# Compressed interaction network over gathered embeddings, followed by a small MLP

A Trainium2 kernel in raw Bass, and a series of changes to it. Each change is traced through the code, then its result is given.

The kernel works through sixteen chunks of 512 columns, each split into four tiles, with one program per engine and semaphores as the only order between them. GpSimd gathers embedding rows into `emb`; the sync engine passes them through a DRAM scratch into `rot` and `spread`, from which the vector engine forms pair products and the tensor engine accumulates the first layer in `X1`. For the second layer the tensor engine writes ten column groups per tile into five rotating PSUM banks, and `OWNER` says whether the vector engine accumulates a group in `accd` or the scalar engine scales it into `prod` for GpSimd to add. The sum `x2` goes through `diag` into `G`, and after the last tile a third layer and an MLP reuse the buffers. Counts such as `y_done`, `acc_step`, `prod_ready`, `pool_step` and `rot_in` grow by a fixed amount per tile or chunk, so the waits on them are built from multiples of the tile or chunk index.

## The inputs

The reference program's inputs, by name, type and shape:

~~~text
dense_ctx: float32 [512, 16]
ids: int32 [512, 39]
tbl_0: float32 [125000, 16]
tbl_1: float32 [1250, 16]
tbl_2: float32 [1250, 16]
tbl_3: float32 [1000, 16]
tbl_4: float32 [1250, 16]
tbl_5: float32 [1250, 16]
tbl_6: float32 [1000, 16]
tbl_7: float32 [1250, 16]
tbl_8: float32 [12500, 16]
tbl_9: float32 [1250, 16]
tbl_10: float32 [1250, 16]
tbl_11: float32 [1000, 16]
tbl_12: float32 [1000, 16]
tbl_13: float32 [1250, 16]
tbl_14: float32 [125000, 16]
tbl_15: float32 [12500, 16]
tbl_16: float32 [125000, 16]
tbl_17: float32 [125000, 16]
tbl_18: float32 [1000, 16]
tbl_19: float32 [125000, 16]
tbl_20: float32 [12500, 16]
tbl_21: float32 [1000, 16]
tbl_22: float32 [12500, 16]
tbl_23: float32 [1000, 16]
tbl_24: float32 [125000, 16]
tbl_25: float32 [1250, 16]
tbl_26: float32 [125000, 16]
tbl_27: float32 [12500, 16]
tbl_28: float32 [12500, 16]
tbl_29: float32 [1000, 16]
tbl_30: float32 [1250, 16]
tbl_31: float32 [12500, 16]
tbl_32: float32 [12500, 16]
tbl_33: float32 [125000, 16]
tbl_34: float32 [1250, 16]
tbl_35: float32 [12500, 16]
tbl_36: float32 [12500, 16]
tbl_37: float32 [1250, 16]
tbl_38: float32 [1000, 16]
W_top1: float32 [400, 512]
b_top1: float32 [512]
W_top2: float32 [512, 256]
b_top2: float32 [256]
W_top3: float32 [256, 1]
L0_rec_f0: float32 [1521, 128]
L0_rec_f1: float32 [4992, 128]
L0_rec_f2: float32 [4992, 128]
~~~

## The kernel

This version passes the check below.

~~~python
from contextlib import ExitStack
import concourse.bass as bass
from concourse import mybir
B, F, D, M = 512, 39, 16, 128
FP = F + 1
TILE = 128
TB = TILE // D
TPC = 4
CHUNK = TPC * TILE
CB = CHUNK // D
GS = 3
GPC = -(-CB // GS)
EARLY = 6
GATHERS_AT = [range(6, 9), range(9, GPC), range(0, 3), range(3, 6)]
GROWS = GS * F
FULL = CB - (GS - 1) * GPC
NCH = B // CB
NT = NCH * TPC
SHIFTS = F // 2 + 1
SPT = 3
ZT = -(-SHIFTS // SPT)
ZROWS = [F * min(SPT, SHIFTS - SPT * t) for t in range(ZT)]
ZMAX = max(ZROWS)
NZ = 4
FG = 4
GROUPS = [list(range(f, min(f + FG, F))) for f in range(0, F, FG)]
NG = len(GROUPS)
OWNER = "DADADADADD"
DF = sum(len(g) for g, o in zip(GROUPS, OWNER) if o == "D")
AG = OWNER.count("A")
A_WIDTH = [len(g) * M for g, o in zip(GROUPS, OWNER) if o == "A"]
NY = 5
H1, H2 = 512, 256
KD = 16
LOADS = ZT + 1
PAIRS_AT = {(0, 0): 0, (0, 4): 1, (0, 6): 2, (0, 9): 3, (1, 4): 4, (1, 6): 5, (1, 9): 6}
WEIGH_AT = {(0, 6): 0, (0, 9): 1, (1, 2): 2, (1, 5): 3, (1, 9): 4, (2, 2): 5, (2, 5): 6}
TURN_AT = (2, 1)
def before(owner, g):
    mine = [GROUPS[i] for i in range(g) if OWNER[i] == owner]
    return len(mine), sum(len(x) for x in mine)
def tower_kernel(nc, args, out):
    fp32, f32r, i32 = mybir.dt.float32, mybir.dt.float32r, mybir.dt.int32
    ALU, ACT, AX = mybir.AluOpType, mybir.ActivationFunctionType, mybir.AxisListType
    ctx = ExitStack()
    with ctx:
        def sb(name, shape, dt=fp32):
            return ctx.enter_context(nc.sbuf_tensor(name, shape, dt))
        def ps(name, cols=512):
            return ctx.enter_context(nc.psum_tensor(name, [128, cols], fp32))
        def sem(name):
            return ctx.enter_context(nc.semaphore(name))
        ident = sb("ident", [128, 128])
        mask = sb("mask", [128, TB])
        base = sb("base", [GROWS, 1], i32)
        w0 = sb("w0", [ZMAX, ZT, M])
        w1h = sb("w1h", [128, F * M], f32r)
        w1l = sb("w1l", [128, F * M], f32r)
        w2 = sb("w2", [128, F, M])
        bias1 = sb("bias1", [128, H1 // 128])
        bias2 = sb("bias2", [128, H2 // 128])
        wt3 = sb("wt3", [128, H2 // 128])
        dense = sb("dense", [KD, B])
        ids_all = sb("ids_all", [GROWS, NCH, GPC], i32)
        rows_all = sb("rows_all", [GROWS, NCH, GPC], i32)
        rows_now = sb("rows_now", [GROWS, GPC], i32)
        emb = sb("emb", [GROWS, GPC, D])
        x0t = sb("x0t", [128, TPC, F])
        spread = sb("spread", [ZMAX, CHUNK])
        rot = sb("rot", [128, ZT, CHUNK])
        pairs = sb("pairs", [128, NZ, CHUNK])
        x1h = sb("x1h", [128, CHUNK], f32r)
        x1l = sb("x1l", [128, CHUNK], f32r)
        accd = sb("accd", [128, 2, 2, M])
        prod = sb("prod", [128, 2, AG, FG * M])
        sum4 = sb("sum4", [128, FG * M])
        sum2 = sb("sum2", [128, 2 * M])
        sum1 = sb("sum1", [128, 3, M])
        x2 = sb("x2", [128, 2, M])
        diag = sb("diag", [128, TPC, TB, FP])
        G = sb("G", [128, FP, B])
        out0 = sb("out0", [128, B])
        flat = G[:, :, :].rearrange("p f b -> p (f b)")
        w1raw = flat[:, 0:F * M]
        w0a = flat[0:ZMAX, F * M:F * M + ZT * M]
        w0b = flat[0:ZMAX, F * M + ZT * M:F * M + 2 * ZT * M]
        h1 = [rot[:, m, :] for m in range(H1 // 128)]
        wt1 = prod[:, :, :, :].rearrange("p a g n -> p (a g n)")[:, 0:4 * H1].rearrange("p (k n) -> p k n", k=4)
        wt2 = pairs[:, 0:2, :].rearrange("p a (k n) -> p (a k) n", n=H2)
        h2 = [pairs[:, 2 + m, :] for m in range(H2 // 128)]
        out2 = sum4
        y = spread[0:1, :]
        Y = [ps(f"Y{i}") for i in range(NY)]
        X1 = ps("X1")
        MISC = ps("MISC")
        XTB = ps("XTB")
        XT = XTB[:, 0:TPC * F].rearrange("p (k f) -> p k f", k=TPC)
        H2P = [Y[4], XTB]
        scratch_t = nc.dram_tensor("x0_scratch", (2 * F, CHUNK), fp32)
        scratch = scratch_t.ap()
        ids_in = sem("ids_in")
        const_in = sem("const_in")
        w0_in = sem("w0_in")
        w1_in = [sem(f"w1_in{i}") for i in range(2)]
        w2_in = sem("w2_in")
        mlp_in = sem("mlp_in")
        rows_ready = sem("rows_ready")
        rows_set = sem("rows_set")
        emb_in = sem("emb_in")
        scratch_in = sem("scratch_in")
        rot_in = sem("rot_in")
        w0_ready = sem("w0_ready")
        w1h_ready = sem("w1h_ready")
        w1l_ready = sem("w1l_ready")
        diag_clear = sem("diag_clear")
        pairs_ready = sem("pairs_ready")
        pairs_used = sem("pairs_used")
        xt_done = sem("xt_done")
        xt_ready = sem("xt_ready")
        diag_ready = sem("diag_ready")
        x1h_ready = sem("x1h_ready")
        x1l_ready = sem("x1l_ready")
        out0_ready = sem("out0_ready")
        y_done = sem("y_done")
        acc_step = sem("acc_step")
        prod_ready = sem("prod_ready")
        pool_step = sem("pool_step")
        g_done = sem("g_done")
        g_stored = sem("g_stored")
        out2_done = sem("out2_done")
        out2_ready = sem("out2_ready")
        h1_done = sem("h1_done")
        h1_act = sem("h1_act")
        h1_dve = sem("h1_dve")
        h2_done = sem("h2_done")
        h2_act = sem("h2_act")
        h2_dve = sem("h2_dve")
        y_sum = sem("y_sum")
        y_ready = sem("y_ready")
        stored = sem("stored")
        POOL_STEPS = AG + 3
        CONST_DMAS, MLP_DMAS = 2, 7
        def x2_count(t):
            return POOL_STEPS * t + POOL_STEPS
        def chunks(eng, body):
            body(0, first=True)
            with eng.Fori(1, NCH - 1) as c:
                body(c)
            body(NCH - 1, last=True)
        def group_cols(g):
            return slice(g * FG * M, min((g + 1) * FG, F) * M)
        block = ctx.enter_context(nc.Block())
        @block.sync
        def _(sp):
            def store_x0(c, before=None):
                sp.wait_ge(emb_in, c * (16 * GPC) + 16 * GPC)
                if before is not None:
                    sp.wait_ge(rot_in, before * (16 * LOADS) + 16 * LOADS)
                for s in range(GS):
                    n = GPC if s < GS - 1 else FULL
                    src = emb[s * F:(s + 1) * F, 0:n, :].rearrange("f i d -> f (i d)")
                    for copy in range(2):
                        sp.dma_start(scratch[copy * F:(copy + 1) * F, s * GPC * D:(s * GPC + n) * D],
                                     src).then_inc(scratch_in, 16)
            def load_x0(c, before=None):
                sp.wait_ge(scratch_in, c * (16 * 2 * GS) + 16 * 2 * GS)
                if before is not None:
                    sp.wait_ge(pairs_ready, before * ZT + ZT)
                for z in range(ZT):
                    sp.dma_start(rot[0:ZROWS[z], z, :],
                                 bass.AP(tensor=scratch_t, offset=SPT * z * CHUNK,
                                         ap=[[CHUNK, ZROWS[z] // F], [CHUNK, F], [1, CHUNK]])).then_inc(rot_in, 16)
                if before is not None:
                    sp.wait_ge(xt_done, c)
                sp.dma_start(spread[:, :], bass.AP(tensor=scratch_t, offset=0, ap=[[0, SPT], [CHUNK, F], [1, CHUNK]])
                             ).then_inc(rot_in, 16)
            sp.dma_start(ids_all[:, :, :].rearrange("p c i -> p (c i)"), args["ids"]).then_inc(ids_in, 16)
            sp.dma_start(base[:, :], args["base"]).then_inc(ids_in, 16)
            sp.dma_start(ident[:, :], args["c_ident"]).then_inc(const_in, 16)
            sp.dma_start(mask[:, :], args["c_mask"]).then_inc(const_in, 16)
            sp.dma_start(w0a, args["w0a"]).then_inc(w0_in, 16)
            sp.dma_start(w0b, args["w0b"]).then_inc(w0_in, 16)
            half = 5 * FG * M
            sp.dma_start(w1raw[:, 0:half], args["w1"][:, 0:half]).then_inc(w1_in[0], 16)
            sp.dma_start(w1raw[:, half:F * M], args["w1"][:, half:F * M]).then_inc(w1_in[1], 16)
            store_x0(0)
            load_x0(0)
            sp.dma_start(w2[:, :, :].rearrange("p f m -> p (f m)"), args["w2"]).then_inc(w2_in, 16)
            with sp.Fori(0, NCH - 1) as c:
                store_x0(c + 1, before=c)
                load_x0(c + 1, before=c)
            sp.dma_start(bias1[:, :], args["b1"]).then_inc(mlp_in, 16)
            sp.dma_start(bias2[:, :], args["b2"]).then_inc(mlp_in, 16)
            sp.dma_start(wt3[:, :], args["w3"]).then_inc(mlp_in, 16)
            sp.dma_start(dense[:, :], args["dense"]).then_inc(mlp_in, 16)
            sp.wait_ge(pool_step, POOL_STEPS * NT)
            w_top1 = args["W_top1"]
            sp.dma_start(wt1[:, 0:3, :], w_top1[0:3 * M, :].rearrange("(k p) n -> p k n", p=128)).then_inc(mlp_in, 16)
            sp.dma_start(wt1[0:KD, 3, :], w_top1[3 * M:3 * M + KD, :]).then_inc(mlp_in, 16)
            sp.dma_start(wt2, args["W_top2"].rearrange("(k p) n -> p k n", p=128)).then_inc(mlp_in, 16)
            sp.wait_ge(y_ready, 1)
            sp.dma_start(out.rearrange("b o -> o b"), y).then_inc(stored, 16)
            sp.wait_ge(stored, 16)
        @block.gpsimd
        def _(pool):
            def set_rows(c, first=False):
                if not first:
                    pool.wait_ge(emb_in, c * (16 * GPC))
                    pool.wait_ge(scratch_in, c * (16 * 2 * GS))
                nc.gpsimd.tensor_copy(rows_now[:, :], rows_all[:, bass.ds(c, 1), :].rearrange("p o i -> p (o i)")
                                      ).then_inc(rows_set, 1)
            def gather(i):
                n = GROWS if i < FULL else GROWS - F
                nc.gpsimd.indirect_dma_start(
                    out=emb[0:n, i, :], out_offset=None, in_=args["tables"],
                    in_offset=bass.IndirectOffsetOnAxis(ap=rows_now[0:n, i:i + 1], axis=0)).then_inc(emb_in, 16)
            def body(c, first=False, gathers=(True, True)):
                for k in range(TPC):
                    t = c * TPC + k
                    par = k % 2
                    fresh = first and k < 2
                    if k == 2 and gathers[1]:
                        set_rows(c + 3)
                        pool.wait_ge(rows_set, c + 4)
                    pool.wait_ge(prod_ready, t * AG + 2)
                    nc.gpsimd.tensor_tensor(sum4[:, :], prod[:, par, 0, :], prod[:, par, 1, :],
                                            ALU.add).then_inc(pool_step, 1)
                    if gathers[k // 2]:
                        for i in GATHERS_AT[k]:
                            gather(i)
                    for a in range(2, AG):
                        n = A_WIDTH[a]
                        pool.wait_ge(prod_ready, t * AG + a + 1)
                        pool.wait_ge(pool_step, t * POOL_STEPS + a - 1)
                        nc.gpsimd.tensor_tensor(sum4[:, 0:n], sum4[:, 0:n], prod[:, par, a, 0:n],
                                                ALU.add).then_inc(pool_step, 1)
                    pool.wait_ge(pool_step, t * POOL_STEPS + AG - 1)
                    nc.gpsimd.tensor_tensor(sum2[:, :], sum4[:, 0:2 * M], sum4[:, 2 * M:4 * M],
                                            ALU.add).then_inc(pool_step, 1)
                    pool.wait_ge(pool_step, t * POOL_STEPS + AG)
                    nc.gpsimd.tensor_tensor(sum1[:, 0, :], sum2[:, 0:M], sum2[:, M:2 * M],
                                            ALU.add).then_inc(pool_step, 1)
                    pool.wait_ge(acc_step, t * DF + DF)
                    nc.gpsimd.tensor_tensor(sum1[:, 1, :], accd[:, par, 0, :], accd[:, par, 1, :],
                                            ALU.add).then_inc(pool_step, 1)
                    pool.wait_ge(pool_step, t * POOL_STEPS + AG + 2)
                    if not fresh:
                        pool.wait_ge(g_done, t - 1)
                    nc.gpsimd.tensor_tensor(x2[:, par, :], sum1[:, 0, :], sum1[:, 1, :],
                                            ALU.add).then_inc(pool_step, 1)
            pool.wait_ge(ids_in, 32)
            nc.gpsimd.tensor_tensor(rows_all[:, :, :].rearrange("p c i -> p (c i)"),
                                    ids_all[:, :, :].rearrange("p c i -> p (c i)"),
                                    base[:, :].to_broadcast([GROWS, NCH * GPC]), ALU.add).then_inc(rows_ready, 1)
            pool.wait_ge(rows_ready, 1)
            for c in range(3):
                set_rows(c, first=c == 0)
                pool.wait_ge(rows_set, c + 1)
                for i in range(GPC if c < 2 else EARLY):
                    gather(i)
            body(0, first=True)
            with pool.Fori(1, NCH - 3) as c:
                body(c)
            body(NCH - 3, gathers=(True, False))
            with pool.Fori(NCH - 2, NCH) as c:
                body(c, gathers=(False, False))
        @block.scalar
        def _(act):
            def keep_xt(c, part):
                tiles = slice(0, TPC - 1) if part == 0 else slice(TPC - 1, TPC)
                act.wait_ge(xt_done, c + 1)
                nc.scalar.copy(x0t[:, tiles, :], XT[:, tiles, :]).then_inc(xt_ready, 1)
            def fill_diag(half):
                for b in range(half * TB // 2, (half + 1) * TB // 2):
                    rows = slice(b * D // 32 * 32, b * D // 32 * 32 + 32)
                    done = nc.scalar.activation(diag[rows, :, b, 0:F], XT[rows, :, :], ACT.Copy,
                                                scale=mask[rows, b:b + 1])
                if half:
                    done.then_inc(diag_ready, 1)
            def x1_high(c, part):
                cols = slice(0, CHUNK - TILE) if part == 0 else slice(CHUNK - TILE, CHUNK)
                act.wait_ge(pairs_used, c * ZT + ZT)
                if part == 1:
                    act.wait_ge(out0_ready, c + 1)
                nc.scalar.copy(x1h[:, cols], X1[:, cols]).then_inc(x1h_ready, 1)
            def store_g(t):
                act.wait_ge(g_done, t + 1)
                nc.scalar.copy(G[:, :, bass.ds(t * TB, TB)].rearrange("p f b -> p b f"),
                               MISC[:, 0:FP * TB].rearrange("p (b f) -> p b f", f=FP)).then_inc(g_stored, 1)
            def body(c, first=False, last=False):
                for k in range(TPC):
                    t = c * TPC + k
                    par = k % 2
                    if k == 0 and not first:
                        act.wait_ge(y_done, t * NG)
                        x1_high(c, 1)
                    if k == TPC - 1 and not last:
                        act.wait_ge(y_done, t * NG)
                        x1_high(c + 1, 0)
                    if not (first and k < 2):
                        store_g(t - 2)
                    for g in range(NG):
                        if OWNER[g] != "A":
                            continue
                        a = before("A", g)[0]
                        if a == 0:
                            act.wait_ge(xt_ready, c * 2 + (1 if k < TPC - 1 else 2))
                            if not (first and k < 2):
                                act.wait_ge(pool_step, x2_count(t - 2))
                        act.wait_ge(y_done, t * NG + g + 1)
                        for i, f in enumerate(GROUPS[g]):
                            done = nc.scalar.activation(
                                prod[:, par, a, i * M:(i + 1) * M], Y[(k * NG + g) % NY][:, i * M:(i + 1) * M],
                                ACT.Copy, scale=x0t[:, k, f:f + 1])
                        done.then_inc(prod_ready, 1)
                        if a == 0 and k == 0 and not first:
                            act.wait_ge(acc_step, t * DF)
                            act.wait_ge(prod_ready, t * AG)
                            keep_xt(c, 1)
                        if a < 2 and k == 1 and not first:
                            fill_diag(a)
                        if a == 1 and k == TPC - 1 and not last:
                            act.wait_ge(acc_step, t * DF)
                            act.wait_ge(prod_ready, t * AG)
                            keep_xt(c + 1, 0)
            for g in range(NG):
                act.wait_ge(w1_in[g // 5], 16)
                nc.scalar.copy(w1h[:, group_cols(g)], w1raw[:, group_cols(g)]).then_inc(w1h_ready, 1)
            keep_xt(0, 0)
            keep_xt(0, 1)
            act.wait_ge(diag_clear, 2)
            fill_diag(0)
            fill_diag(1)
            x1_high(0, 0)
            x1_high(0, 1)
            chunks(act, body)
            store_g(NT - 2)
            store_g(NT - 1)
            act.wait_ge(mlp_in, 16 * MLP_DMAS)
            for m in range(1, H1 // 128, 2):
                act.wait_ge(h1_done, m + 1)
                nc.scalar.activation(h1[m], Y[m][:, :], ACT.Relu, bias=bias1[:, m:m + 1]).then_inc(h1_act, 1)
            act.wait_ge(h2_done, 2)
            nc.scalar.activation(h2[1], H2P[1][:, :], ACT.Relu, bias=bias2[:, 1:2]).then_inc(h2_act, 1)
        @block.vector
        def _(dve):
            def form_pairs(c, z, first=False):
                rows = ZROWS[z]
                dve.wait_ge(rot_in, c * (16 * LOADS) + 16 * LOADS)
                if not first or z >= NZ:
                    dve.wait_ge(pairs_used, c * ZT + (z - NZ + 1))
                nc.vector.tensor_tensor(pairs[0:rows, z % NZ, :], rot[0:rows, z, :], spread[0:rows, :],
                                        ALU.mult).then_inc(pairs_ready, 1)
            def x1_low(c, part):
                cols = slice(0, CHUNK - TILE) if part == 0 else slice(CHUNK - TILE, CHUNK)
                dve.wait_ge(x1h_ready, c * 2 + part + 1)
                nc.vector.tensor_tensor(x1l[:, cols], X1[:, cols], x1h[:, cols].bitcast(fp32),
                                        ALU.subtract).then_inc(x1l_ready, 1)
            def sum_out0(c):
                nc.vector.tensor_reduce(out0[:, bass.ds(c * CB, CB)], X1[:, :].rearrange("p (b d) -> p b d", d=D),
                                        AX.X, ALU.add).then_inc(out0_ready, 1)
            def body(c, first=False, last=False):
                for k in range(TPC):
                    t = c * TPC + k
                    par = k % 2
                    dve.wait_ge(xt_ready, c * 2 + (1 if k < TPC - 1 else 2))
                    if not (first and k < 2):
                        dve.wait_ge(pool_step, x2_count(t - 2))
                    for g in range(NG):
                        if OWNER[g] != "D":
                            continue
                        n = before("D", g)[1]
                        dve.wait_ge(y_done, t * NG + g + 1)
                        for i, f in enumerate(GROUPS[g]):
                            acc = accd[:, par, (n + i) % 2, :]
                            src = Y[(k * NG + g) % NY][:, i * M:(i + 1) * M]
                            if n + i < 2:
                                nc.vector.tensor_scalar(acc, src, x0t[:, k, f:f + 1], None,
                                                        ALU.mult).then_inc(acc_step, 1)
                            else:
                                dve.wait_ge(acc_step, t * DF + n + i - 1)
                                nc.vector.scalar_tensor_tensor(
                                    out=acc, in0=src, scalar=x0t[:, k, f:f + 1], in1=acc,
                                    op0=ALU.mult, op1=ALU.add).then_inc(acc_step, 1)
                        if (k, g) == (0, 0) and not first:
                            x1_low(c, 1)
                        if (k, g) in PAIRS_AT and not last:
                            form_pairs(c + 1, PAIRS_AT[k, g])
                        if (k, g) == (TPC - 1, 2) and not last:
                            x1_low(c + 1, 0)
                        if (k, g) == (TPC - 1, 6) and not last:
                            sum_out0(c + 1)
            nc.vector.memset(diag[:, :, :, :], 0.0).then_inc(diag_clear, 1)
            dve.wait_ge(diag_clear, 1)
            dve.wait_ge(const_in, 16 * CONST_DMAS)
            nc.vector.tensor_copy(diag[:, :, :, F], mask[:, :].rearrange("p (o b) -> p o b", o=1)
                                  .to_broadcast([128, TPC, TB])).then_inc(diag_clear, 1)
            dve.wait_ge(w0_in, 32)
            nc.vector.tensor_tensor(w0[:, :, :].rearrange("p z m -> p (z m)"), w0a, w0b, ALU.add).then_inc(w0_ready, 1)
            for g in range(NG):
                dve.wait_ge(w1h_ready, g + 1)
                nc.vector.tensor_tensor(w1l[:, group_cols(g)], w1raw[:, group_cols(g)],
                                        w1h[:, group_cols(g)].bitcast(fp32), ALU.subtract).then_inc(w1l_ready, 1)
            for z in range(ZT):
                form_pairs(0, z, first=True)
            x1_low(0, 0)
            sum_out0(0)
            x1_low(0, 1)
            chunks(dve, body)
            dve.wait_ge(out2_done, 1)
            nc.vector.tensor_copy(out2[:, :], X1[:, :]).then_inc(out2_ready, 1)
            dve.wait_ge(mlp_in, 16 * MLP_DMAS)
            for m in range(0, H1 // 128, 2):
                dve.wait_ge(h1_done, m + 1)
                nc.vector.tensor_scalar(h1[m], Y[m][:, :], bias1[:, m:m + 1], 0.0, ALU.add,
                                        ALU.max).then_inc(h1_dve, 1)
            dve.wait_ge(h2_done, 1)
            nc.vector.tensor_scalar(h2[0], H2P[0][:, :], bias2[:, 0:1], 0.0, ALU.add, ALU.max).then_inc(h2_dve, 1)
            dve.wait_ge(y_sum, 1)
            nc.vector.tensor_copy(y, MISC[0:1, :]).then_inc(y_ready, 1)
        @block.tensor
        def _(pe):
            def weigh_pairs(c, z, first=False):
                pe.wait_ge(pairs_ready, c * ZT + z + 1)
                if z == 0 and not first:
                    pe.wait_ge(x1l_ready, c * 2)
                rows = ZROWS[z]
                nc.tensor.matmul(X1[:, :], w0[0:rows, z, :], pairs[0:rows, z % NZ, :],
                                 start=(z == 0), stop=(z == ZT - 1)).then_inc(pairs_used, 1)
            def await_x0(c, first=False):
                pe.wait_ge(rot_in, c * (16 * LOADS) + 16 * LOADS)
                if not first:
                    pe.wait_ge(diag_ready, c)
            def turn_x0():
                for k in range(TPC):
                    done = nc.tensor.transpose(XT[:, k, :], spread[0:F, k * TILE:(k + 1) * TILE], ident[0:F, 0:F])
                done.then_inc(xt_done, 1)
            def g_part(t, c, k, first=False):
                pe.wait_ge(pool_step, x2_count(t))
                pe.wait_ge(diag_ready, c + 1)
                if not first:
                    pe.wait_ge(g_stored, t)
                nc.tensor.matmul(MISC[:, 0:FP * TB], x2[:, k % 2, :], diag[:, k, :, :].rearrange("p b f -> p (b f)"),
                                 start=True, stop=True).then_inc(g_done, 1)
            def bank_free(c, k, g, first):
                q = k * NG + g - NY
                if q < 0 and first:
                    return
                t = c * TPC + (q // NG)
                gg = q % NG
                if OWNER[gg] == "D":
                    pe.wait_ge(acc_step, t * DF + (before("D", gg)[1] + len(GROUPS[gg])))
                else:
                    pe.wait_ge(prod_ready, t * AG + (before("A", gg)[0] + 1))
            def body(c, first=False, last=False):
                for k in range(TPC):
                    if k == 0:
                        pe.wait_ge(x1l_ready, c * 2 + 1)
                    if k == TPC - 1:
                        pe.wait_ge(x1l_ready, c * 2 + 2)
                    for g in range(NG):
                        if first and k == 0:
                            pe.wait_ge(w1l_ready, g + 1)
                        if (k, g) == TURN_AT and not last:
                            await_x0(c + 1)
                        bank_free(c, k, g, first)
                        out_y = Y[(k * NG + g) % NY][:, 0:len(GROUPS[g]) * M]
                        cols = group_cols(g)
                        here = slice(k * TILE, (k + 1) * TILE)
                        nc.tensor.matmul(out_y, x1h[:, here], w1h[:, cols], start=True, stop=False)
                        nc.tensor.matmul(out_y, x1h[:, here], w1l[:, cols], start=False, stop=False)
                        nc.tensor.matmul(out_y, x1l[:, here], w1h[:, cols], start=False,
                                         stop=True).then_inc(y_done, 1)
                        if (k, g) in WEIGH_AT and not last:
                            weigh_pairs(c + 1, WEIGH_AT[k, g])
                        if (k, g) == TURN_AT and not last:
                            turn_x0()
                        if g == 8 and not (first and k == 0):
                            if k == 0:
                                g_part(c * TPC - 1, c - 1, TPC - 1)
                            else:
                                g_part(c * TPC + k - 1, c, k - 1, first=first and k == 1)
            pe.wait_ge(const_in, 16 * CONST_DMAS)
            await_x0(0, first=True)
            turn_x0()
            pe.wait_ge(w0_ready, 1)
            for z in range(ZT):
                weigh_pairs(0, z, first=True)
            chunks(pe, body)
            g_part(NT - 1, NCH - 1, TPC - 1)
            pe.wait_ge(w2_in, 16)
            pe.wait_ge(g_stored, NT)
            for f in range(F):
                done = nc.tensor.matmul(X1[:, :], w2[:, f, :], G[:, f, :], start=(f == 0), stop=(f == F - 1))
            done.then_inc(out2_done, 1)
            pe.wait_ge(mlp_in, 16 * MLP_DMAS)
            for part, (rows, src) in enumerate([(M, out0[:, :]), (M, G[:, F, :]), (KD, dense[:, :]),
                                                (M, out2[:, :])]):
                if part == 3:
                    pe.wait_ge(out2_ready, 1)
                kt = [0, 1, 3, 2][part]
                for m in range(H1 // 128):
                    done = nc.tensor.matmul(Y[m][:, :], wt1[0:rows, kt, m * 128:(m + 1) * 128], src,
                                            start=(part == 0), stop=(part == 3))
                    if part == 3:
                        done.then_inc(h1_done, 1)
            for m in range(H2 // 128):
                for kt in range(H1 // 128):
                    if m == 0:
                        if kt % 2:
                            pe.wait_ge(h1_act, kt // 2 + 1)
                        else:
                            pe.wait_ge(h1_dve, kt // 2 + 1)
                    done = nc.tensor.matmul(H2P[m][:, :], wt2[:, kt, m * 128:(m + 1) * 128], h1[kt],
                                            start=(kt == 0), stop=(kt == H1 // 128 - 1))
                done.then_inc(h2_done, 1)
            pe.wait_ge(h2_dve, 1)
            nc.tensor.matmul(MISC[0:1, :], wt3[:, 0:1], h2[0], start=True, stop=False)
            pe.wait_ge(h2_act, 1)
            nc.tensor.matmul(MISC[0:1, :], wt3[:, 1:2], h2[1], start=False, stop=True).then_inc(y_sum, 1)
def constants(np, sizes):
    mask = np.zeros((128, TB), np.float32)
    mask[np.arange(128), np.arange(128) // D] = 1.0
    first = np.cumsum([0] + sizes[:-1]).astype(np.int32)
    return {"c_mask": mask, "c_ident": np.eye(128, dtype=np.float32), "base": np.tile(first, GS).reshape(GROWS, 1)}
def kernel(**inputs):
    import numpy as _np
    import concourse.bacc as _bacc
    from concourse import mybir as _mybir
    from concourse.bass_utils import run_bass_kernel_spmd as _run
    a = {k: _np.asarray(v) for k, v in inputs.items()}
    w0 = a["L0_rec_f0"].reshape(F, F, M)
    w0a = _np.zeros((ZMAX, ZT, M), _np.float32)
    w0b = _np.zeros((ZMAX, ZT, M), _np.float32)
    for s in range(SHIFTS):
        f = _np.arange(F)
        rows = (s % SPT) * F + f
        w0a[rows, s // SPT] = w0[f, (f + s) % F]
        if s:
            w0b[rows, s // SPT] = w0[(f + s) % F, f]
    ids = _np.zeros((GS, F, NCH, GPC), a["ids"].dtype)
    by_chunk = a["ids"].reshape(NCH, CB, F).transpose(2, 0, 1)
    for s in range(GS):
        part = by_chunk[:, :, s * GPC:(s + 1) * GPC]
        ids[s, :, :, 0:part.shape[2]] = part
    tables = [a[f"tbl_{f}"] for f in range(F)]
    arrays = {"tables": _np.concatenate(tables, axis=0)}
    arrays.update(constants(_np, [t.shape[0] for t in tables]))
    arrays.update({
        "ids": ids.reshape(GROWS, NCH * GPC),
        "w0a": w0a.reshape(ZMAX, ZT * M), "w0b": w0b.reshape(ZMAX, ZT * M),
        "w1": a["L0_rec_f1"].reshape(F, M, M).transpose(1, 0, 2).reshape(M, F * M),
        "w2": a["L0_rec_f2"].reshape(F, M, M).transpose(1, 0, 2).reshape(M, F * M),
        "W_top1": a["W_top1"], "W_top2": a["W_top2"],
        "b1": a["b_top1"].reshape(H1 // 128, 128).T, "b2": a["b_top2"].reshape(H2 // 128, 128).T,
        "w3": a["W_top3"].reshape(H2 // 128, 128).T, "dense": a["dense_ctx"].T,
    })
    nc = _bacc.Bacc("TRN2", target_bir_lowering=False, num_devices=1)
    placed, args = {}, {}
    for name, v in arrays.items():
        v = _np.ascontiguousarray(v)
        placed[f"in_{name}"] = v
        args[name] = nc.dram_tensor(f"in_{name}", v.shape, _mybir.dt.from_np(v.dtype), kind="ExternalInput").ap()
    out = nc.dram_tensor("out_y", (B, 1), _mybir.dt.float32, kind="ExternalOutput").ap()
    tower_kernel(nc, args, out)
    r = _run(nc, [placed], core_ids=[0])
    return r.results[0]["out_y"]
~~~

## The check

Each version is built for the chip and then run in the instruction-level simulator with its race detector on. The run must end, and the outputs must be finite and agree with the reference within bounds. A version can fail by a data race (a PSUM bank conflict among them), a semaphore race, a deadlock, NaN or inf, wrong values, a read of memory that it has not written, or a refusal by the build. The simulator fills memory that was never written with NaN and refuses most reads of bytes that still belong to an earlier tile.

## Change 1, to the kernel above

~~~diff
--- before.py
+++ after.py
@@ -10,8 +10,6 @@
 CB = CHUNK // D
 GS = 3
 GPC = -(-CB // GS)
-EARLY = 6
-GATHERS_AT = [range(6, 9), range(9, GPC), range(0, 3), range(3, 6)]
 GROWS = GS * F
 FULL = CB - (GS - 1) * GPC
 NCH = B // CB
@@ -25,7 +23,7 @@
 FG = 4
 GROUPS = [list(range(f, min(f + FG, F))) for f in range(0, F, FG)]
 NG = len(GROUPS)
-OWNER = "DADADADADD"
+OWNER = "DADDADDADD"
 DF = sum(len(g) for g, o in zip(GROUPS, OWNER) if o == "D")
 AG = OWNER.count("A")
 A_WIDTH = [len(g) * M for g, o in zip(GROUPS, OWNER) if o == "A"]
@@ -33,9 +31,8 @@
 H1, H2 = 512, 256
 KD = 16
 LOADS = ZT + 1
-PAIRS_AT = {(0, 0): 0, (0, 4): 1, (0, 6): 2, (0, 9): 3, (1, 4): 4, (1, 6): 5, (1, 9): 6}
+PAIRS_AT = {(0, 0): 0, (0, 3): 1, (0, 6): 2, (0, 9): 3, (1, 3): 4, (1, 6): 5, (1, 9): 6}
 WEIGH_AT = {(0, 6): 0, (0, 9): 1, (1, 2): 2, (1, 5): 3, (1, 9): 4, (2, 2): 5, (2, 5): 6}
-TURN_AT = (2, 1)
 def before(owner, g):
     mine = [GROUPS[i] for i in range(g) if OWNER[i] == owner]
     return len(mine), sum(len(x) for x in mine)
@@ -163,17 +160,17 @@
                         sp.dma_start(scratch[copy * F:(copy + 1) * F, s * GPC * D:(s * GPC + n) * D],
                                      src).then_inc(scratch_in, 16)
             def load_x0(c, before=None):
+                if before is not None:
+                    sp.wait_ge(xt_done, before + 1)
                 sp.wait_ge(scratch_in, c * (16 * 2 * GS) + 16 * 2 * GS)
                 if before is not None:
                     sp.wait_ge(pairs_ready, before * ZT + ZT)
+                sp.dma_start(spread[:, :], bass.AP(tensor=scratch_t, offset=0, ap=[[0, SPT], [CHUNK, F], [1, CHUNK]])
+                             ).then_inc(rot_in, 16)
                 for z in range(ZT):
                     sp.dma_start(rot[0:ZROWS[z], z, :],
                                  bass.AP(tensor=scratch_t, offset=SPT * z * CHUNK,
                                          ap=[[CHUNK, ZROWS[z] // F], [CHUNK, F], [1, CHUNK]])).then_inc(rot_in, 16)
-                if before is not None:
-                    sp.wait_ge(xt_done, c)
-                sp.dma_start(spread[:, :], bass.AP(tensor=scratch_t, offset=0, ap=[[0, SPT], [CHUNK, F], [1, CHUNK]])
-                             ).then_inc(rot_in, 16)
             sp.dma_start(ids_all[:, :, :].rearrange("p c i -> p (c i)"), args["ids"]).then_inc(ids_in, 16)
             sp.dma_start(base[:, :], args["base"]).then_inc(ids_in, 16)
             sp.dma_start(ident[:, :], args["c_ident"]).then_inc(const_in, 16)
@@ -214,19 +211,20 @@
                 nc.gpsimd.indirect_dma_start(
                     out=emb[0:n, i, :], out_offset=None, in_=args["tables"],
                     in_offset=bass.IndirectOffsetOnAxis(ap=rows_now[0:n, i:i + 1], axis=0)).then_inc(emb_in, 16)
-            def body(c, first=False, gathers=(True, True)):
+            def body(c, first=False, gathers=True):
                 for k in range(TPC):
                     t = c * TPC + k
                     par = k % 2
                     fresh = first and k < 2
-                    if k == 2 and gathers[1]:
-                        set_rows(c + 3)
-                        pool.wait_ge(rows_set, c + 4)
+                    if gathers:
+                        if k == 0:
+                            set_rows(c + 2)
+                            pool.wait_ge(rows_set, c + 3)
                     pool.wait_ge(prod_ready, t * AG + 2)
                     nc.gpsimd.tensor_tensor(sum4[:, :], prod[:, par, 0, :], prod[:, par, 1, :],
                                             ALU.add).then_inc(pool_step, 1)
-                    if gathers[k // 2]:
-                        for i in GATHERS_AT[k]:
+                    if gathers:
+                        for i in range(k * GPC // TPC, (k + 1) * GPC // TPC):
                             gather(i)
                     for a in range(2, AG):
                         n = A_WIDTH[a]
@@ -253,17 +251,16 @@
                                     ids_all[:, :, :].rearrange("p c i -> p (c i)"),
                                     base[:, :].to_broadcast([GROWS, NCH * GPC]), ALU.add).then_inc(rows_ready, 1)
             pool.wait_ge(rows_ready, 1)
-            for c in range(3):
+            for c in range(2):
                 set_rows(c, first=c == 0)
                 pool.wait_ge(rows_set, c + 1)
-                for i in range(GPC if c < 2 else EARLY):
+                for i in range(GPC):
                     gather(i)
             body(0, first=True)
-            with pool.Fori(1, NCH - 3) as c:
+            with pool.Fori(1, NCH - 2) as c:
                 body(c)
-            body(NCH - 3, gathers=(True, False))
             with pool.Fori(NCH - 2, NCH) as c:
-                body(c, gathers=(False, False))
+                body(c, gathers=False)
         @block.scalar
         def _(act):
             def keep_xt(c, part):
@@ -321,7 +318,6 @@
                             fill_diag(a)
                         if a == 1 and k == TPC - 1 and not last:
                             act.wait_ge(acc_step, t * DF)
-                            act.wait_ge(prod_ready, t * AG)
                             keep_xt(c + 1, 0)
             for g in range(NG):
                 act.wait_ge(w1_in[g // 5], 16)
@@ -388,7 +384,7 @@
                             form_pairs(c + 1, PAIRS_AT[k, g])
                         if (k, g) == (TPC - 1, 2) and not last:
                             x1_low(c + 1, 0)
-                        if (k, g) == (TPC - 1, 6) and not last:
+                        if (k, g) == (TPC - 1, 5) and not last:
                             sum_out0(c + 1)
             nc.vector.memset(diag[:, :, :, :], 0.0).then_inc(diag_clear, 1)
             dve.wait_ge(diag_clear, 1)
@@ -461,7 +457,7 @@
                     for g in range(NG):
                         if first and k == 0:
                             pe.wait_ge(w1l_ready, g + 1)
-                        if (k, g) == TURN_AT and not last:
+                        if (k, g) == (2, 7) and not last:
                             await_x0(c + 1)
                         bank_free(c, k, g, first)
                         out_y = Y[(k * NG + g) % NY][:, 0:len(GROUPS[g]) * M]
@@ -473,7 +469,7 @@
                                          stop=True).then_inc(y_done, 1)
                         if (k, g) in WEIGH_AT and not last:
                             weigh_pairs(c + 1, WEIGH_AT[k, g])
-                        if (k, g) == TURN_AT and not last:
+                        if (k, g) == (2, 7) and not last:
                             turn_x0()
                         if g == 8 and not (first and k == 0):
                             if k == 0:
~~~

The change gives seven groups to the vector engine, gathers two chunks ahead, loads `spread` before `rot`, shifts several schedule points and drops a `prod_ready` wait. Two things are to be checked: whether the scalar engine's reads of `x0t` are ordered before `keep_xt(c + 1, 0)` overwrites those tiles, and whether `emb` and `rows_now` are rewritten only after their earlier contents have been used.

`keep_xt(c + 1, 0)` writes `x0t` tiles 0 to 2 in tile k = 3, after scalar group a = 1, which is now g = 4. The scalar engine last reads those tiles in group 7 of k = 2, whose increment brings `prod_ready` to `t * AG`, with AG = 3. Before the matmuls of (3, 2), `bank_free` has q = 32 - 5 = 27, group 7 of k = 2, so the tensor engine waits for exactly that count. The scalar engine's wait for `y_done` at `t * NG + 5` includes (3, 2), so its own reads are finished. `acc_step` at `t * DF`, 27 a tile, covers the vector reads.

`set_rows(c + 2)` waits for `emb_in` at (c + 2) * 176, so the eleven gathers of every earlier chunk have used `rows_now`, and for `scratch_in` at (c + 2) * 96, so six stores a chunk have read `emb`. The per-tile ranges 0–2, 2–5, 5–8 and 8–11 issue each gather once. The prologue serves chunks 0 and 1, and bodies 0 to 13 serve chunks 2 to 15. The `spread` load, now ahead of `rot`, still follows `pairs_ready` and `xt_done` for the chunk before, so both of its readers are done.

Verdict: it passes the check.

Result: the version passed the check.

## Change 2, on top of change 1

~~~diff
--- before.py
+++ after.py
@@ -318,6 +318,7 @@
                             fill_diag(a)
                         if a == 1 and k == TPC - 1 and not last:
                             act.wait_ge(acc_step, t * DF)
+                            act.wait_ge(prod_ready, t * AG)
                             keep_xt(c + 1, 0)
             for g in range(NG):
                 act.wait_ge(w1_in[g // 5], 16)
@@ -384,7 +385,7 @@
                             form_pairs(c + 1, PAIRS_AT[k, g])
                         if (k, g) == (TPC - 1, 2) and not last:
                             x1_low(c + 1, 0)
-                        if (k, g) == (TPC - 1, 5) and not last:
+                        if (k, g) == (TPC - 1, 6) and not last:
                             sum_out0(c + 1)
             nc.vector.memset(diag[:, :, :, :], 0.0).then_inc(diag_clear, 1)
             dve.wait_ge(diag_clear, 1)
~~~

The change adds a `prod_ready` wait before `keep_xt(c + 1, 0)` and moves `sum_out0(c + 1)` from group 5 to group 6 of the last tile. Two things are to be checked: whether the count `t * AG` is always reached without help from what follows the wait, and whether `sum_out0` reads `X1` after its last `weigh_pairs` and before the next chunk overwrites it.

In the version it starts from, AG is 3 and the scalar engine increments `prod_ready` once for each of groups 1, 4 and 7. The count `t * AG` is complete when group 7 of tile t - 1 ends. All those activations stand before the new wait in the scalar engine's own program, and a program that has reached the wait has already passed their waits and issued them. Nothing after the wait contributes to the count, so it cannot block for good.

Group 6 is marked "D" in `OWNER`, so the moved `sum_out0(c + 1)` is issued at (3, 6). Earlier, at (3, 2), `x1_low(c + 1, 0)` waited for `x1h_ready`, and `x1_high(c + 1, 0)` behind it waited for `pairs_used` at (c + 1) * 7 + 7. All seven `weigh_pairs` matmuls have therefore finished in `X1`. The next writer, `weigh_pairs(c + 2, 0)`, waits for `x1l_ready` at (c + 2) * 2. That needs `x1_low(c + 1, 1)`, which needs `x1_high(c + 1, 1)`, which waits for `out0_ready` at c + 2, the increment of this very reduction.

Verdict: it passes the check.

Result: the version passed the check.

## Change 3, to the kernel above

~~~diff
--- before.py
+++ after.py
@@ -35,6 +35,7 @@
 LOADS = ZT + 1
 PAIRS_AT = {(0, 0): 0, (0, 4): 1, (0, 6): 2, (0, 9): 3, (1, 4): 4, (1, 6): 5, (1, 9): 6}
 WEIGH_AT = {(0, 6): 0, (0, 9): 1, (1, 2): 2, (1, 5): 3, (1, 9): 4, (2, 2): 5, (2, 5): 6}
+MERGE_AT = 4, 6
 TURN_AT = (2, 1)
 def before(owner, g):
     mine = [GROUPS[i] for i in range(g) if OWNER[i] == owner]
@@ -75,7 +76,7 @@
         prod = sb("prod", [128, 2, AG, FG * M])
         sum4 = sb("sum4", [128, FG * M])
         sum2 = sb("sum2", [128, 2 * M])
-        sum1 = sb("sum1", [128, 3, M])
+        sum1 = sb("sum1", [128, 2, M])
         x2 = sb("x2", [128, 2, M])
         diag = sb("diag", [128, TPC, TB, FP])
         G = sb("G", [128, FP, B])
@@ -125,6 +126,8 @@
         acc_step = sem("acc_step")
         prod_ready = sem("prod_ready")
         pool_step = sem("pool_step")
+        pair_summed = sem("pair_summed")
+        x2_ready = sem("x2_ready")
         g_done = sem("g_done")
         g_stored = sem("g_stored")
         out2_done = sem("out2_done")
@@ -138,9 +141,9 @@
         y_sum = sem("y_sum")
         y_ready = sem("y_ready")
         stored = sem("stored")
-        POOL_STEPS = AG + 3
+        POOL_STEPS = AG + 1
         CONST_DMAS, MLP_DMAS = 2, 7
-        def x2_count(t):
+        def summed(t):
             return POOL_STEPS * t + POOL_STEPS
         def chunks(eng, body):
             body(0, first=True)
@@ -193,7 +196,7 @@
             sp.dma_start(bias2[:, :], args["b2"]).then_inc(mlp_in, 16)
             sp.dma_start(wt3[:, :], args["w3"]).then_inc(mlp_in, 16)
             sp.dma_start(dense[:, :], args["dense"]).then_inc(mlp_in, 16)
-            sp.wait_ge(pool_step, POOL_STEPS * NT)
+            sp.wait_ge(x2_ready, NT)
             w_top1 = args["W_top1"]
             sp.dma_start(wt1[:, 0:3, :], w_top1[0:3 * M, :].rearrange("(k p) n -> p k n", p=128)).then_inc(mlp_in, 16)
             sp.dma_start(wt1[0:KD, 3, :], w_top1[3 * M:3 * M + KD, :]).then_inc(mlp_in, 16)
@@ -238,15 +241,9 @@
                     nc.gpsimd.tensor_tensor(sum2[:, :], sum4[:, 0:2 * M], sum4[:, 2 * M:4 * M],
                                             ALU.add).then_inc(pool_step, 1)
                     pool.wait_ge(pool_step, t * POOL_STEPS + AG)
-                    nc.gpsimd.tensor_tensor(sum1[:, 0, :], sum2[:, 0:M], sum2[:, M:2 * M],
-                                            ALU.add).then_inc(pool_step, 1)
-                    pool.wait_ge(acc_step, t * DF + DF)
-                    nc.gpsimd.tensor_tensor(sum1[:, 1, :], accd[:, par, 0, :], accd[:, par, 1, :],
-                                            ALU.add).then_inc(pool_step, 1)
-                    pool.wait_ge(pool_step, t * POOL_STEPS + AG + 2)
                     if not fresh:
-                        pool.wait_ge(g_done, t - 1)
-                    nc.gpsimd.tensor_tensor(x2[:, par, :], sum1[:, 0, :], sum1[:, 1, :],
+                        pool.wait_ge(x2_ready, t - 1)
+                    nc.gpsimd.tensor_tensor(sum1[:, par, :], sum2[:, 0:M], sum2[:, M:2 * M],
                                             ALU.add).then_inc(pool_step, 1)
             pool.wait_ge(ids_in, 32)
             nc.gpsimd.tensor_tensor(rows_all[:, :, :].rearrange("p c i -> p (c i)"),
@@ -306,7 +303,7 @@
                         if a == 0:
                             act.wait_ge(xt_ready, c * 2 + (1 if k < TPC - 1 else 2))
                             if not (first and k < 2):
-                                act.wait_ge(pool_step, x2_count(t - 2))
+                                act.wait_ge(pool_step, summed(t - 2))
                         act.wait_ge(y_done, t * NG + g + 1)
                         for i, f in enumerate(GROUPS[g]):
                             done = nc.scalar.activation(
@@ -359,13 +356,24 @@
             def sum_out0(c):
                 nc.vector.tensor_reduce(out0[:, bass.ds(c * CB, CB)], X1[:, :].rearrange("p (b d) -> p b d", d=D),
                                         AX.X, ALU.add).then_inc(out0_ready, 1)
+            def merge_own(t, par):
+                dve.wait_ge(acc_step, t * DF + DF)
+                nc.vector.tensor_tensor(accd[:, par, 0, :], accd[:, par, 0, :], accd[:, par, 1, :],
+                                        ALU.add).then_inc(pair_summed, 1)
+            def merge_x2(t, par, fresh=False):
+                dve.wait_ge(pair_summed, t + 1)
+                dve.wait_ge(pool_step, summed(t))
+                if not fresh:
+                    dve.wait_ge(g_done, t - 1)
+                nc.vector.tensor_tensor(x2[:, par, :], accd[:, par, 0, :], sum1[:, par, :],
+                                        ALU.add).then_inc(x2_ready, 1)
             def body(c, first=False, last=False):
                 for k in range(TPC):
                     t = c * TPC + k
                     par = k % 2
                     dve.wait_ge(xt_ready, c * 2 + (1 if k < TPC - 1 else 2))
                     if not (first and k < 2):
-                        dve.wait_ge(pool_step, x2_count(t - 2))
+                        dve.wait_ge(x2_ready, t - 1)
                     for g in range(NG):
                         if OWNER[g] != "D":
                             continue
@@ -382,6 +390,10 @@
                                 nc.vector.scalar_tensor_tensor(
                                     out=acc, in0=src, scalar=x0t[:, k, f:f + 1], in1=acc,
                                     op0=ALU.mult, op1=ALU.add).then_inc(acc_step, 1)
+                        if g == MERGE_AT[0] and not (first and k == 0):
+                            merge_own(t - 1, 1 - par)
+                        if g == MERGE_AT[1] and not (first and k == 0):
+                            merge_x2(t - 1, 1 - par, fresh=first and k < 3)
                         if (k, g) == (0, 0) and not first:
                             x1_low(c, 1)
                         if (k, g) in PAIRS_AT and not last:
@@ -407,6 +419,8 @@
             sum_out0(0)
             x1_low(0, 1)
             chunks(dve, body)
+            merge_own(NT - 1, (NT - 1) % 2)
+            merge_x2(NT - 1, (NT - 1) % 2)
             dve.wait_ge(out2_done, 1)
             nc.vector.tensor_copy(out2[:, :], X1[:, :]).then_inc(out2_ready, 1)
             dve.wait_ge(mlp_in, 16 * MLP_DMAS)
@@ -436,7 +450,7 @@
                     done = nc.tensor.transpose(XT[:, k, :], spread[0:F, k * TILE:(k + 1) * TILE], ident[0:F, 0:F])
                 done.then_inc(xt_done, 1)
             def g_part(t, c, k, first=False):
-                pe.wait_ge(pool_step, x2_count(t))
+                pe.wait_ge(x2_ready, t + 1)
                 pe.wait_ge(diag_ready, c + 1)
                 if not first:
                     pe.wait_ge(g_stored, t)
~~~

The change moves the last two additions of each tile from GpSimd to the vector engine, as `merge_own` and `merge_x2`, with new semaphores `pair_summed` and `x2_ready`. Two things are to be checked: whether `accd`, `sum1` and `x2` are each reused only after the reader two tiles back has finished, and whether the waits among `pool_step`, `x2_ready` and `g_done` form no cycle.

The vector engine starts tile t with `dve.wait_ge(x2_ready, t - 1)`, so `merge_x2(t - 2)` is done, and it had waited for `pair_summed` at t - 1. Both halves of `accd[:, par]` are free. GpSimd writes `sum1[:, par, :]` after `x2_ready` at t - 1, when `merge_x2(t - 2)` has read it. `merge_x2(t)` writes `x2[:, par, :]` after `g_done` at t - 1, when `g_part` of tile t - 2 has read it; the exempt tiles 0 and 1 have no earlier reader. GpSimd takes 1 + 2 + 1 + 1 = 5 steps a tile, equal to `POOL_STEPS`.

Groups 4 and 6 belong to the vector engine, so both merges of tile t - 1 are issued in tile t. `merge_x2(t - 1)` needs GpSimd's tile t - 1, whose `x2_ready` wait is t - 2, met by a merge in vector tile t - 2. Its `g_done` wait is also t - 2, met by `g_part(t - 3)` in tensor tile t - 2. `g_part(t - 1)` comes after group 8 of tile t, beyond the matmuls of groups 4 and 6 that the vector engine needs. Each wait points to earlier work, so no circle closes.

Verdict: it passes the check.

Result: the version passed the check.

## Change 4, on top of change 1

~~~diff
--- before.py
+++ after.py
@@ -312,7 +312,6 @@
                         done.then_inc(prod_ready, 1)
                         if a == 0 and k == 0 and not first:
                             act.wait_ge(acc_step, t * DF)
-                            act.wait_ge(prod_ready, t * AG)
                             keep_xt(c, 1)
                         if a < 2 and k == 1 and not first:
                             fill_diag(a)
~~~

The change removes the scalar engine's wait on `prod_ready` before `keep_xt(c, 1)` and keeps the wait on `acc_step`. Two things are to be checked: whether the scalar engine's reads of the last `x0t` tile in the previous chunk are ordered before `keep_xt(c, 1)` overwrites it, and whether `acc_step` at `t * DF` covers every vector-engine read of that tile.

Tile 3 of `x0t` is the `scale` of scalar groups 1, 4 and 7 in tile t - 1, and `keep_xt(c, 1)` rewrites it in tile t, k = 0, after group 1. With AG = 3, group 7 brings `prod_ready` to `t * AG`. No remaining wait that the write rests on asks for that. `y_done` at `t * NG + 2` rests on `bank_free` for (0, 1), where q = -4 gives group 6, a vector group. The tensor engine's latest `prod_ready` wait, before (3, 9), has q = 34: group 4, count `(t - 1) * AG + 2`. The `pool_step` wait reaches only tile t - 2.

`acc_step` counts one for each vector read, and `t * DF` with DF = 27 covers all those of tile t - 1. It says nothing of scalar reads. At t = 4 the read with f = 28, first of group 7, is therefore unordered against the write of `x0t`, a data race. The Trainium skill's ScalarE page lets neighbouring ACTIVATEs overlap by about 93 ns, and four activations stand between, so harm on a chip is unlikely; the check's rule is broken.

Verdict: it fails with a data race.

Result: the version failed with a data race.

~~~text
RaceCondition: Single-core race (core 0)
WRITE(x0t) without proper synchronization with prior op READ(x0t) which is Activation instruction #71, but this WRITE is only synchronized with Activation instructions through #70.
Prior Instruction I-769 : ACT Activation wait:S[y_done]>=38 out=[dt.float32@prod_set+2560:[[3072, 128], [1, 128]]] in=[dt.float32@Y2_set:[[512, 128], [1, 128]], 0, dt.float32@x0t_set+145:[[156, 128], [1, 1]], 0] func=ActivationFunctionType.Copy 
Current Instruction I-825 : ACT TensorCopy wait:S[xt_done]>=R[Activation_tmp_788] out=[dt.float32@x0t_set+117:[[156, 128], [1, 39]]] in=[dt.float32@XTB_set+117:[[512, 128], [1, 39]]]  update:S[xt_ready]++1
~~~

## Change 5, on top of change 1

~~~diff
--- before.py
+++ after.py
@@ -149,22 +149,21 @@
         block = ctx.enter_context(nc.Block())
         @block.sync
         def _(sp):
-            def store_x0(c, before=None):
-                sp.wait_ge(emb_in, c * (16 * GPC) + 16 * GPC)
-                if before is not None:
-                    sp.wait_ge(rot_in, before * (16 * LOADS) + 16 * LOADS)
+            def store_x0(gathered, loaded):
+                sp.wait_ge(emb_in, gathered)
+                if loaded is not None:
+                    sp.wait_ge(rot_in, loaded)
                 for s in range(GS):
                     n = GPC if s < GS - 1 else FULL
                     src = emb[s * F:(s + 1) * F, 0:n, :].rearrange("f i d -> f (i d)")
                     for copy in range(2):
                         sp.dma_start(scratch[copy * F:(copy + 1) * F, s * GPC * D:(s * GPC + n) * D],
                                      src).then_inc(scratch_in, 16)
-            def load_x0(c, before=None):
-                if before is not None:
-                    sp.wait_ge(xt_done, before + 1)
-                sp.wait_ge(scratch_in, c * (16 * 2 * GS) + 16 * 2 * GS)
-                if before is not None:
-                    sp.wait_ge(pairs_ready, before * ZT + ZT)
+            def load_x0(written, paired, turned):
+                sp.wait_ge(scratch_in, written)
+                if paired is not None:
+                    sp.wait_ge(pairs_ready, paired)
+                    sp.wait_ge(xt_done, turned)
                 sp.dma_start(spread[:, :], bass.AP(tensor=scratch_t, offset=0, ap=[[0, SPT], [CHUNK, F], [1, CHUNK]])
                              ).then_inc(rot_in, 16)
                 for z in range(ZT):
@@ -180,12 +179,16 @@
             half = 5 * FG * M
             sp.dma_start(w1raw[:, 0:half], args["w1"][:, 0:half]).then_inc(w1_in[0], 16)
             sp.dma_start(w1raw[:, half:F * M], args["w1"][:, half:F * M]).then_inc(w1_in[1], 16)
-            store_x0(0)
-            load_x0(0)
+            store_x0(16 * GPC, None)
+            load_x0(16 * 2 * GS, None, None)
             sp.dma_start(w2[:, :, :].rearrange("p f m -> p (f m)"), args["w2"]).then_inc(w2_in, 16)
-            with sp.Fori(0, NCH - 1) as c:
-                store_x0(c + 1, before=c)
-                load_x0(c + 1, before=c)
+            with sp.Fori(1, NCH) as c:
+                gathered = sp.snap(c * (16 * GPC) + 16 * GPC)
+                loaded = sp.snap(c * (16 * LOADS))
+                written = sp.snap(c * (16 * 2 * GS) + 16 * 2 * GS)
+                paired = sp.snap(c * ZT)
+                store_x0(gathered, loaded)
+                load_x0(written, paired, c)
             sp.dma_start(bias1[:, :], args["b1"]).then_inc(mlp_in, 16)
             sp.dma_start(bias2[:, :], args["b2"]).then_inc(mlp_in, 16)
             sp.dma_start(wt3[:, :], args["w3"]).then_inc(mlp_in, 16)
@@ -312,12 +315,12 @@
                         done.then_inc(prod_ready, 1)
                         if a == 0 and k == 0 and not first:
                             act.wait_ge(acc_step, t * DF)
-                            act.wait_ge(prod_ready, t * AG)
                             keep_xt(c, 1)
                         if a < 2 and k == 1 and not first:
                             fill_diag(a)
                         if a == 1 and k == TPC - 1 and not last:
                             act.wait_ge(acc_step, t * DF)
+                            act.wait_ge(prod_ready, t * AG)
                             keep_xt(c + 1, 0)
             for g in range(NG):
                 act.wait_ge(w1_in[g // 5], 16)
~~~

The change passes `store_x0` and `load_x0` thresholds computed with `sp.snap`, and moves the `prod_ready` wait from before `keep_xt(c, 1)` to before `keep_xt(c + 1, 0)`. Two things are to be checked: whether the snapped thresholds equal the earlier counts in every pass of `sp.Fori(1, NCH)`, and whether all reads of the last `x0t` tile are ordered before `keep_xt(c, 1)` writes it.

For loop index c from 1 to 15 the snapped values are c * 176 + 176 for `emb_in`, c * 128 for `rot_in`, c * 96 + 96 for `scratch_in` and c * 7 for `pairs_ready`, with `xt_done` at c. The version it starts from ran 0 to 14 with c + 1 and `before=c`, which gives the same numbers over fifteen passes. The wait on `xt_done` still stands before the `spread` DMA. This place holds.

`keep_xt(c, 1)` writes `x0t` tile 3 in tile t, k = 0. The scalar engine read that tile in groups 1, 4 and 7 of tile t - 1; at t = 4 those reads bring `prod_ready` to 10, 11 and 12. The added wait sits in tile 3 after group 4 and asks for 3 * 3 = 9, tiles 0 to 2 only. `y_done` at 42 rests on `bank_free` for (0, 1), group 6, a vector group, and the tensor engine's latest `prod_ready` wait was 11. `acc_step` counts vector work.

No wait that the write rests on asks for 12, so the reads of group 7 race with the write. Four activations stand between them in ScalarE's strict FIFO queue, so harm on a chip is unlikely; the check's rule is broken.

Verdict: it fails with a data race.

Result: the version failed with a data race.

~~~text
RaceCondition: Single-core race (core 0)
WRITE(x0t) without proper synchronization with prior op READ(x0t) which is Activation instruction #71, but this WRITE is only synchronized with Activation instructions through #70.
Prior Instruction I-764 : ACT Activation wait:S[y_done]>=38 out=[dt.float32@prod_set+2560:[[3072, 128], [1, 128]]] in=[dt.float32@Y2_set:[[512, 128], [1, 128]], 0, dt.float32@x0t_set+145:[[156, 128], [1, 1]], 0] func=ActivationFunctionType.Copy 
Current Instruction I-820 : ACT TensorCopy wait:S[xt_done]>=R[Activation_tmp_783] out=[dt.float32@x0t_set+117:[[156, 128], [1, 39]]] in=[dt.float32@XTB_set+117:[[512, 128], [1, 39]]]  update:S[xt_ready]++1
~~~

## Change 6, on top of change 1

~~~diff
--- before.py
+++ after.py
@@ -149,22 +149,21 @@
         block = ctx.enter_context(nc.Block())
         @block.sync
         def _(sp):
-            def store_x0(c, before=None):
+            def store_x0(c, first=False):
                 sp.wait_ge(emb_in, c * (16 * GPC) + 16 * GPC)
-                if before is not None:
-                    sp.wait_ge(rot_in, before * (16 * LOADS) + 16 * LOADS)
+                if not first:
+                    sp.wait_ge(rot_in, c * (16 * LOADS))
                 for s in range(GS):
                     n = GPC if s < GS - 1 else FULL
                     src = emb[s * F:(s + 1) * F, 0:n, :].rearrange("f i d -> f (i d)")
                     for copy in range(2):
                         sp.dma_start(scratch[copy * F:(copy + 1) * F, s * GPC * D:(s * GPC + n) * D],
                                      src).then_inc(scratch_in, 16)
-            def load_x0(c, before=None):
-                if before is not None:
-                    sp.wait_ge(xt_done, before + 1)
+            def load_x0(c, first=False):
                 sp.wait_ge(scratch_in, c * (16 * 2 * GS) + 16 * 2 * GS)
-                if before is not None:
-                    sp.wait_ge(pairs_ready, before * ZT + ZT)
+                if not first:
+                    sp.wait_ge(pairs_ready, c * ZT)
+                    sp.wait_ge(xt_done, c)
                 sp.dma_start(spread[:, :], bass.AP(tensor=scratch_t, offset=0, ap=[[0, SPT], [CHUNK, F], [1, CHUNK]])
                              ).then_inc(rot_in, 16)
                 for z in range(ZT):
@@ -180,12 +179,12 @@
             half = 5 * FG * M
             sp.dma_start(w1raw[:, 0:half], args["w1"][:, 0:half]).then_inc(w1_in[0], 16)
             sp.dma_start(w1raw[:, half:F * M], args["w1"][:, half:F * M]).then_inc(w1_in[1], 16)
-            store_x0(0)
-            load_x0(0)
+            store_x0(0, first=True)
+            load_x0(0, first=True)
             sp.dma_start(w2[:, :, :].rearrange("p f m -> p (f m)"), args["w2"]).then_inc(w2_in, 16)
-            with sp.Fori(0, NCH - 1) as c:
-                store_x0(c + 1, before=c)
-                load_x0(c + 1, before=c)
+            with sp.Fori(1, NCH) as c:
+                store_x0(c)
+                load_x0(c)
             sp.dma_start(bias1[:, :], args["b1"]).then_inc(mlp_in, 16)
             sp.dma_start(bias2[:, :], args["b2"]).then_inc(mlp_in, 16)
             sp.dma_start(wt3[:, :], args["w3"]).then_inc(mlp_in, 16)
@@ -203,9 +202,11 @@
             def set_rows(c, first=False):
                 if not first:
                     pool.wait_ge(emb_in, c * (16 * GPC))
-                    pool.wait_ge(scratch_in, c * (16 * 2 * GS))
                 nc.gpsimd.tensor_copy(rows_now[:, :], rows_all[:, bass.ds(c, 1), :].rearrange("p o i -> p (o i)")
                                       ).then_inc(rows_set, 1)
+                pool.wait_ge(rows_set, c + 1)
+                if not first:
+                    pool.wait_ge(scratch_in, c * (16 * 2 * GS))
             def gather(i):
                 n = GROWS if i < FULL else GROWS - F
                 nc.gpsimd.indirect_dma_start(
@@ -219,13 +220,11 @@
                     if gathers:
                         if k == 0:
                             set_rows(c + 2)
-                            pool.wait_ge(rows_set, c + 3)
+                        for i in range(k * GPC // TPC, (k + 1) * GPC // TPC):
+                            gather(i)
                     pool.wait_ge(prod_ready, t * AG + 2)
                     nc.gpsimd.tensor_tensor(sum4[:, :], prod[:, par, 0, :], prod[:, par, 1, :],
                                             ALU.add).then_inc(pool_step, 1)
-                    if gathers:
-                        for i in range(k * GPC // TPC, (k + 1) * GPC // TPC):
-                            gather(i)
                     for a in range(2, AG):
                         n = A_WIDTH[a]
                         pool.wait_ge(prod_ready, t * AG + a + 1)
@@ -253,7 +252,6 @@
             pool.wait_ge(rows_ready, 1)
             for c in range(2):
                 set_rows(c, first=c == 0)
-                pool.wait_ge(rows_set, c + 1)
                 for i in range(GPC):
                     gather(i)
             body(0, first=True)
@@ -318,6 +316,7 @@
                             fill_diag(a)
                         if a == 1 and k == TPC - 1 and not last:
                             act.wait_ge(acc_step, t * DF)
+                            act.wait_ge(prod_ready, t * AG)
                             keep_xt(c + 1, 0)
             for g in range(NG):
                 act.wait_ge(w1_in[g // 5], 16)
~~~

The change reindexes the sync loop, moves the `rows_set` wait into `set_rows` and the `scratch_in` wait to its end, issues each tile's gathers before its `prod_ready` wait and adds one `prod_ready` wait. Two things are to be checked: whether every gather into `emb` follows the stores that read the previous chunk, and whether GpSimd's wait on `scratch_in` can be met without the additions that follow it.

In `set_rows(c + 2)` the copy into `rows_now` follows `emb_in` at (c + 2) * 176, so all eleven gathers of each earlier chunk have used the old indices. Then come `rows_set` at c + 3 and `scratch_in` at (c + 2) * 96. Each chunk has six stores of 16, so that count means `emb` has been read for chunks 0 to c + 1. All gathers of tiles 0 to 3 stand after this wait in GpSimd's program, although now ahead of `prod_ready`.

For that count the sync engine runs `store_x0(c + 1)`. It needs gathers issued in body c - 1 or the prologue, and `rot_in` at (c + 1) * 128, which is `load_x0(c)`. That load needs `pairs_ready` at c * 7 and `xt_done` at c. Chunk c - 1's pairs and transposes belong to body c - 2, at tiles 0 to 2, or to the prologue for chunk 0. GpSimd has already finished its additions for body c - 2 when it reaches body c, so the wait needs nothing behind it. The new `prod_ready` wait asks for scalar groups of earlier tiles, already issued.

Verdict: it passes the check.

Result: the version passed the check.

## Change 7, on top of change 6

~~~diff
--- before.py
+++ after.py
@@ -310,13 +310,11 @@
                         done.then_inc(prod_ready, 1)
                         if a == 0 and k == 0 and not first:
                             act.wait_ge(acc_step, t * DF)
-                            act.wait_ge(prod_ready, t * AG)
                             keep_xt(c, 1)
                         if a < 2 and k == 1 and not first:
                             fill_diag(a)
                         if a == 1 and k == TPC - 1 and not last:
                             act.wait_ge(acc_step, t * DF)
-                            act.wait_ge(prod_ready, t * AG)
                             keep_xt(c + 1, 0)
             for g in range(NG):
                 act.wait_ge(w1_in[g // 5], 16)
~~~

The change removes both scalar-engine waits on `prod_ready` that precede `keep_xt(c, 1)` and `keep_xt(c + 1, 0)`. Two things are to be checked: whether the reads of `x0t` tile 3 as `scale` are complete before `keep_xt(c, 1)` writes it, and whether the reads of tiles 0 to 2 are ordered, through `y_done` and `bank_free`, before `keep_xt(c + 1, 0)` writes them.

With AG = 3 the scalar engine reads `x0t` tile 3 as `scale` in groups 1, 4 and 7 of k = 3. The next tile t has k = 0, and there `keep_xt(c, 1)` follows group 1. The wait before that group, `y_done` at `t * NG + 2`, depends on `bank_free` for (0, 0) and (0, 1): q = -5 and -4, groups 5 and 6, both vector groups checked by `acc_step`. `bank_free` checks group 7 only before (0, 2). The remaining `acc_step` wait at `t * DF` counts vector steps, and `pool_step` reaches tile t - 2. The four reads of group 7, f = 28 to 31, are thus unordered against the write of tile 3.

For tiles 0 to 2 the last scalar read is group 7 of k = 2. Before (3, 2), q = 27 makes the tensor engine wait for its `prod_ready`, and the scalar engine waits for `y_done` at `t * NG + 5` before `keep_xt(c + 1, 0)`. That place holds without the removed line.

Tile 3 is a data race at t = 4, c = 1. Four activations stand between in ScalarE's strict FIFO queue, so harm on a chip is unlikely; the check's rule is broken.

Verdict: it fails with a data race.

Result: the version failed with a data race.

~~~text
RaceCondition: Single-core race (core 0)
WRITE(x0t) without proper synchronization with prior op READ(x0t) which is Activation instruction #71, but this WRITE is only synchronized with Activation instructions through #70.
Prior Instruction I-763 : ACT Activation wait:S[y_done]>=38 out=[dt.float32@prod_set+2560:[[3072, 128], [1, 128]]] in=[dt.float32@Y2_set:[[512, 128], [1, 128]], 0, dt.float32@x0t_set+145:[[156, 128], [1, 1]], 0] func=ActivationFunctionType.Copy 
Current Instruction I-819 : ACT TensorCopy wait:S[xt_done]>=R[Activation_tmp_782] out=[dt.float32@x0t_set+117:[[156, 128], [1, 39]]] in=[dt.float32@XTB_set+117:[[512, 128], [1, 39]]]  update:S[xt_ready]++1
~~~

## Change 8, on top of change 3

~~~diff
--- before.py
+++ after.py
@@ -196,7 +196,7 @@
             sp.dma_start(bias2[:, :], args["b2"]).then_inc(mlp_in, 16)
             sp.dma_start(wt3[:, :], args["w3"]).then_inc(mlp_in, 16)
             sp.dma_start(dense[:, :], args["dense"]).then_inc(mlp_in, 16)
-            sp.wait_ge(x2_ready, NT)
+            sp.wait_ge(pool_step, POOL_STEPS * NT)
             w_top1 = args["W_top1"]
             sp.dma_start(wt1[:, 0:3, :], w_top1[0:3 * M, :].rearrange("(k p) n -> p k n", p=128)).then_inc(mlp_in, 16)
             sp.dma_start(wt1[0:KD, 3, :], w_top1[3 * M:3 * M + KD, :]).then_inc(mlp_in, 16)
~~~

The change makes the sync engine wait for `pool_step` at `POOL_STEPS * NT`, in place of `x2_ready` at `NT`, before it loads the top weights. Two things are to be checked: whether that count implies that every read and write of `prod` is finished before `wt1` lands there, and whether every use of `pairs` is ordered before `wt2` lands in it.

With AG = 4, GpSimd makes five increments of `pool_step` a tile: three for `sum4`, one for `sum2`, one for `sum1`. Over 64 tiles that is 320, exactly `POOL_STEPS * NT`, so the count is full only when every addition has completed. All reads of `prod` are among the `sum4` additions. Those waited for `prod_ready` up to `t * AG + 4`, 256 in the last tile, so the scalar engine's writes are finished too. The final merges may still run, but they touch `accd`, `sum1` and `x2`, none of which `wt1` or `wt2` covers.

`pairs` is last written by `form_pairs(15, 6)` and last read by `weigh_pairs(15, 6)`, in body 14 at (2, 5), which waits for `pairs_ready` and brings `pairs_used` to 112. In tile k = 3 of that body the scalar engine runs `x1_high(15, 0)`, which waits for `pairs_used` at 15 * 7 + 7 = 112. Its products for tiles 60 to 63 are issued after that wait, GpSimd waits for them through `prod_ready`, and the 320 depends on GpSimd. The loads into `wt1` and `wt2` therefore follow every use.

Verdict: it passes the check.

Result: the version passed the check.
